# A change to a kernel

A Trainium2 kernel in Tile for eight cores. Each change is traced through the code before it is run; then its result is given, and at the end why.

## The inputs

From the reference program:

~~~python
kernel_name = 'mk_flamingo_gated_d1_seqx_r4_93889f'
~~~

The reference program's inputs, by name, type and shape, before any split over the cores:

~~~text
x: bfloat16 [32, 112, 256]
ctx_512: bfloat16 [32, 375, 128]
g_xattn: bfloat16 [1]
g_ffn: bfloat16 [1]
L0_xattn_Wq: bfloat16 [256, 1024]
L0_xattn_Wk: bfloat16 [128, 1024]
L0_xattn_Wv: bfloat16 [128, 1024]
L0_xattn_Wo: bfloat16 [1024, 256]
L0_xattn_bo: bfloat16 [256]
L0_ffn_router_w: bfloat16 [256, 14]
L0_ffn_rms_w: bfloat16 [14, 256]
L0_ffn_w1: bfloat16 [14, 256, 512]
L0_ffn_w2: bfloat16 [14, 512, 256]
L0_ffn_rms_w_s: bfloat16 [2, 256]
L0_ffn_w1_s: bfloat16 [2, 256, 512]
L0_ffn_w2_s: bfloat16 [2, 512, 256]
~~~

## The kernel

This version passes the check below.

~~~python
import concourse.tile as tile
import concourse.bass as bass
from concourse import mybir
from concourse.masks import make_identity
from concourse.libnrt import PhysicalAddress, logical_to_physical_core_id
from concourse.kernels.custom_comms.operand import get_peer_info
BF = mybir.dt.bfloat16
F32 = mybir.dt.float32
I32 = mybir.dt.int32
AF = mybir.ActivationFunctionType
ALU = mybir.AluOpType
AX = mybir.AxisListType
ET = mybir.EngineType
PSUM = bass.MemoryType.PSUM
NB, NT, D = 4, 112, 256
NTOK = NB * NT
NM, KV = 375, 128
MC = 125
NH, HD = 16, 64
NE, NR, HID = 16, 14, 512
CAP = 128
NBLK = -(-NTOK // CAP)
SL = 2 * NTOK
BLK = 128
NK = SL // BLK
LN_EPS, RMS_EPS, GATE_EPS = 1e-5, 1.1920929e-07, 1e-9
AXES = ("core_a", "core_b", "hbm")
def input_shard_spec():
    return {"x": (AXES, None, None), "ctx_512": (AXES, None, None)}
def kernel(tc, ins, outs):
    nc = tc.nc
    V, A, G, T, SP = nc.vector, nc.scalar, nc.gpsimd, nc.tensor, nc.sync
    out = outs[0]
    with tc.tile_pool(name="const", bufs=1) as cp, tc.tile_pool(name="work", bufs=2) as wp, \
            tc.tile_pool(name="pj", bufs=2, space=PSUM) as pj, \
            tc.manual_schedule(engines={ET.PE, ET.DVE, ET.Activation, ET.Pool}):
        apc = tc.tile_pool(name="att", bufs=1)
        ap = apc.__enter__()
        xt = cp.tile([NT, NB, D], BF, name="xt")
        ct = ap.tile([MC, NB, 3, KV], BF, name="ct")
        wk = ap.tile([128, 1024], BF, name="wk")
        wv = ap.tile([128, 1024], BF, name="wv")
        wq = ap.tile([128, 2, 1024], BF, name="wq")
        gx = cp.tile([128, 2], BF, name="gx")
        bo = cp.tile([128, D], BF, name="bo")
        rtw = cp.tile([128, 2, NR], BF, name="rtw")
        rws = cp.tile([NE, D], BF, name="rws")
        wo = cp.tile([128, 8, D], BF, name="wo")
        w1 = cp.tile([128, NE, 2, HID], BF, name="w1")
        w2 = cp.tile([128, NE, 4, D], BF, name="w2")
        cx = ins["ctx_512"][:, :, :].rearrange("b (p c) d -> p b c d", c=3)
        A.dma_start(out=xt[:], in_=ins["x"][:, :, :].rearrange("b n d -> n b d"))
        SP.dma_start(out=wk[:], in_=ins["L0_xattn_Wk"][:, :])
        A.dma_start(out=ct[:, 0:2], in_=cx[:, 0:2])
        SP.dma_start(out=wv[:], in_=ins["L0_xattn_Wv"][:, :])
        A.dma_start(out=ct[:, 2:4], in_=cx[:, 2:4])
        SP.dma_start(out=wq[:], in_=ins["L0_xattn_Wq"][:, :].rearrange("(k p) f -> p k f", p=128))
        SP.dma_start(out=gx[:, 0:1], in_=ins["g_xattn"][:].rearrange("(a b) -> a b", a=1).to_broadcast([128, 1]))
        SP.dma_start(out=gx[:, 1:2], in_=ins["g_ffn"][:].rearrange("(a b) -> a b", a=1).to_broadcast([128, 1]))
        SP.dma_start(out=bo[:], in_=ins["L0_xattn_bo"][:].rearrange("(a b) -> a b", a=1).to_broadcast([128, D]))
        SP.dma_start(out=rtw[:], in_=ins["L0_ffn_router_w"][:, :].rearrange("(k p) e -> p k e", p=128))
        SP.dma_start(out=rws[0:NR], in_=ins["L0_ffn_rms_w"][:, :])
        SP.dma_start(out=rws[NR:NE], in_=ins["L0_ffn_rms_w_s"][:, :])
        SP.dma_start(out=wo[:], in_=ins["L0_xattn_Wo"][:, :].rearrange("(k p) f -> p k f", p=128))
        for e in [14, 15] + list(range(NR)):
            s1 = ins["L0_ffn_w1"][e] if e < NR else ins["L0_ffn_w1_s"][e - NR]
            s2 = ins["L0_ffn_w2"][e] if e < NR else ins["L0_ffn_w2_s"][e - NR]
            SP.dma_start(out=w1[:, e], in_=s1.rearrange("(k p) f -> p k f", p=128))
            SP.dma_start(out=w2[:, e], in_=s2.rearrange("(k p) f -> p k f", p=128))
        cold = ap.tile([128, 128], BF, name="cold")
        V.memset(cold[:], 0.0)
        ident = cp.tile([128, 128], BF, name="ident")
        make_identity(nc, ident[:])
        A.preload_act_table_set("natural_log_exp_and_others")
        ones = cp.tile([128, 128], BF, name="ones")
        G.memset(ones[:], 1.0)
        mhalf = cp.tile([128, NB], F32, name="mhalf")
        G.memset(mhalf[:], -0.5)
        onef = cp.tile([128, 1], F32, name="onef")
        G.memset(onef[:], 1.0)
        tg = cp.tile([128, 2], F32, name="tg")
        rwf = cp.tile([128, 2, NE], F32, name="rwf")
        load = {"A": 0.0, "V": 0.0}
        def evac(out_, in_, n):
            ca, cv = 0.05 + n * 0.833e-3, 0.07 + n * 1.04e-3
            if load["A"] + ca <= load["V"] + cv:
                load["A"] += ca
                A.copy(out_, in_)
            else:
                load["V"] += cv
                V.tensor_copy(out_, in_)
        xT = ap.tile([128, 2, NTOK], BF, name="xT")
        cT = ap.tile([128, NB * NM], BF, name="cT")
        QT = ap.tile([128, 8, NTOK], BF, name="QT")
        wkT = ap.tile([128, 8, 128], BF, name="wkT")
        QK = ap.tile([128, 2, 8, NTOK], BF, name="QK")
        VT = [ap.tile([MC, 3, NH * HD], BF, name="VT%d" % b) for b in range(NB)]
        xb = cp.tile([NT, NB, D], F32, name="xb")
        x1 = cp.tile([NT, NB, D], F32, name="x1")
        xr = cp.tile([NT, NB, D], BF, name="xr")
        xrT = cp.tile([128, 2, NTOK], BF, name="xrT")
        inv2 = cp.tile([NT, NB], F32, name="inv2")
        oh = cp.tile([NT, NB, 2, NR], BF, name="oh")
        gt = cp.tile([NT, NB, 2, NR], BF, name="gt")
        mask = cp.tile([NT, NB, NR], BF, name="mask")
        gsum = cp.tile([NT, NR], BF, name="gsum")
        gate = cp.tile([NT, NB, 2], F32, name="gate")
        lg = cp.tile([NT, NB, NR], F32, name="lg")
        ex = cp.tile([NT, NB, NR], F32, name="ex")
        m8 = cp.tile([NT, NB, 8], F32, name="m8")
        pos = cp.tile([NT, NB, 2], F32, name="pos")
        off = cp.tile([1, 16], F32, name="off")
        offi = cp.tile([1, 16], I32, name="offi")
        P = cp.tile([NT, NB, SL], BF, name="P")
        PG = cp.tile([NT, NB, SL], BF, name="PG")
        hsh = cp.tile([128, 2, 4, NTOK], BF, name="hsh")
        hs = {e: hsh[:, e - 14] for e in (14, 15)}
        key = cp.tile([1, 2, 32], F32, name="key")
        mvx = cp.tile([NT, NB, 2], F32, name="mvx")
        rsx = cp.tile([NT, NB], F32, name="rsx")
        mv2 = cp.tile([NT, NB, 2], F32, name="mv2")
        big = cp.tile([128, 4 * NT], F32, name="big")
        ok = cp.tile([128, 1], BF, name="ok")
        ci = cp.tile([1, 4], I32, name="ci")
        cw = cp.tile([1, 4], F32, name="cw")
        cf = cp.tile([1, 16], F32, name="cf")
        over = cp.tile([1, NBLK, NR], F32, name="over")
        step = cp.tile([1, NBLK, NR], F32, name="step")
        OT, hj = [None] * NB, []
        def mm(out_, lhsT, rhs, start, stop):
            m = lhsT.shape[-1]
            for r in (slice(0, 64), slice(64, m)):
                T.matmul(out_[r], lhsT[:, r], rhs, start=start, stop=stop, skip_group_check=True)
        def pjt(shape, dt, name):
            return pj.tile(shape, dt, name=name, tag="pj")
        with tc.tile_pool(name="p1", bufs=6, space=PSUM) as p1:
            def p1t(shape, dt, name):
                return p1.tile(shape, dt, name=name, tag="p1")
            def ctx_t(b, eng):
                pt = p1t([128, 3, 128], BF, "ptc")
                for c in range(3):
                    T.transpose(pt[:, c, 0:MC], ct[:, b, c, :], ident[:MC, :MC])
                o = cT[:, b * NM:(b + 1) * NM].rearrange("p (c m) -> p c m", c=3)
                if eng is A:
                    A.copy(o, pt[:, :, 0:MC])
                else:
                    V.tensor_copy(o, pt[:, :, 0:MC])
            def proj_q(j):
                pq = p1t([128, 512], F32, "pq")
                for k in range(2):
                    T.matmul(pq[:, 0:NTOK], wq[:, k, j * 128:(j + 1) * 128], xT[:, k, :], start=(k == 0), stop=(k == 1))
                evac(QT[:, j, :], pq[:, 0:NTOK], NTOK)
            def wk_t(i):
                pt = p1t([128, 4, 128], BF, "ptk")
                for j in range(4):
                    T.transpose(pt[:, j, :], wk[:, (i * 4 + j) * 128:(i * 4 + j + 1) * 128], ident[:])
                evac(wkT[:, i * 4:(i + 1) * 4, :], pt[:], 512)
            def proj_qk(j):
                pq = [p1t([128, 512], F32, "pqk") for o in range(2)]
                for o in range(2):
                    r = slice(o * 64, o * 64 + 64)
                    T.matmul(pq[o][:, 0:NTOK], wkT[r, j, :], QT[r, j, :], start=True, stop=True)
                for o in range(2):
                    evac(QK[:, o, j, :], pq[o][:, 0:NTOK], NTOK)
            def proj_v(b, c, g, p1t=p1t, copy=None):
                pv = p1t([128, 512], F32, "pv")
                (mm if copy else T.matmul)(pv[:MC, :], cT[:, b * NM + c * MC: b * NM + (c + 1) * MC],
                                           wv[:, g * 512:(g + 1) * 512], start=True, stop=True)
                (copy or (lambda o, i: evac(o, i, 512)))(VT[b][:, c, g * 512:(g + 1) * 512], pv[:MC, :])
            def x_t(b, xn):
                pt = p1t([128, 2, NT], BF, "ptx")
                for k in range(2):
                    T.transpose(pt[:, k, :], xn[:, k * 128:(k + 1) * 128], ident[:NT, :NT])
                evac(xT[:, :, b * NT:(b + 1) * NT], pt[:], 2 * NT)
            def warm_up(n):
                pw = p1t([128, 64], F32, "pw")
                for i in range(n):
                    T.matmul(pw[:], cold[:], cold[:, 0:64], start=True, stop=True)
            load["V"] += 0.3
            vs = [(b, c, g) for b in range(NB) for c in range(3) for g in range(2)]
            for b in range(NB):
                st = wp.tile([NT, 6], F32, name="st", bufs=4)
                V.bn_stats(out=st[:], in_=xt[:, b, :])
                V.bn_aggr(out=mvx[:, b, :], in_=st[:])
            G.tensor_scalar_add(rsx[:], mvx[:, :, 1], LN_EPS)
            G.tensor_tensor(rsx[:], rsx[:], mhalf[:NT], op=ALU.pow)
            load["V"] += 2.6
            warm_up(44)
            wk_t(0)
            wk_t(1)
            warm_up(22)
            ctx_t(0, A)
            ctx_t(1, A)
            warm_up(10)
            load["A"] += 0.7
            for v in vs[0:5]:
                proj_v(*v)
            xns = []
            for b in range(NB):
                xn = wp.tile([NT, D], BF, name="xn", bufs=4)
                V.tensor_scalar(xn[:], xt[:, b, :], mvx[:, b, 0:1], rsx[:, b:b + 1], op0=ALU.subtract, op1=ALU.mult)
                xns.append(xn)
            load["V"] += 1.0
            for v in vs[5:9]:
                proj_v(*v)
            for b in range(NB):
                x_t(b, xns[b])
            ctx_t(2, A)
            ctx_t(3, V)
            load["A"] += 0.4
            load["V"] += 0.4
            for v in vs[9:12]:
                proj_v(*v)
            for j in range(8):
                proj_q(j)
                if j:
                    proj_qk(j - 1)
            proj_qk(7)
        euler = cp.tile([NT, NR], F32, name="euler")
        G.memset(euler[:], 2.718281828459045)
        tri = cp.tile([NT, NT], BF, name="tri")
        G.memset(tri[:], 1.0)
        G.affine_select(out=tri[:], in_=tri[:], compare_op=ALU.is_gt, fill=0.0, base=0,
                        pattern=[[1, NT]], channel_multiplier=-1)
        ioti = ap.tile([NT, SL], I32, name="ioti")
        G.iota(ioti[:], pattern=[[1, SL]], base=0, channel_multiplier=0)
        iot = cp.tile([NT, SL], mybir.dt.float16, name="iot")
        G.tensor_copy(iot[:], ioti[:])
        ioe = cp.tile([NT, NR], F32, name="ioe")
        G.tensor_copy(ioe[:], ioti[:, 0:NR])
        G.memset(big[:], 0.0)
        G.memset(cw[:], 0.0)
        G.memset(cf[:], -1e6)
        G.memset(off[:], 0.0)
        G.memset(key[:], -1e6)
        for n in range(NBLK):
            G.memset(step[:, n, :], float(n * CAP))
        A.activation(tg[:], gx[:], AF.Exp, scale=2.0)
        V.tensor_scalar(tg[:], tg[:], 1.0, None, op0=ALU.add)
        V.reciprocal(tg[:], tg[:])
        V.tensor_scalar(tg[:], tg[:], -2.0, 1.0, op0=ALU.mult, op1=ALU.add)
        bog = wp.tile([NT, D], F32, name="bog", bufs=1)
        G.tensor_scalar(bog[:], bo[:NT, :], tg[:NT, 0:1], None, op0=ALU.mult)
        for b in range(NB):
            G.tensor_tensor(xb[:, b, :], bog[:], xt[:, b, :], op=ALU.add)
        py_of = {}
        def out_proj(b, g):
            if g == 0:
                py_of[b] = pjt([128, 512], F32, "py")
            py = py_of[b]
            for j in range(g * 4, g * 4 + 4):
                mm(py[:NT, 0:D], OT[b][:, j, :], wo[:, j, :], start=(j == 0), stop=(j == 7))
            if g == 0:
                return
            V.scalar_tensor_tensor(out=x1[:, b, :], in0=py[:NT, 0:D], scalar=tg[:NT, 0:1], in1=xb[:, b, :],
                                   op0=ALU.mult, op1=ALU.add)
            st = wp.tile([NT, 6], F32, name="st", bufs=4)
            V.bn_stats(out=st[:], in_=x1[:, b, :])
            V.bn_aggr(out=mv2[:, b, :], in_=st[:])
            s = wp.tile([NT, 1], F32, name="s2")
            G.tensor_scalar(s[:], mv2[:, b, 1:2], 1.0 + RMS_EPS, RMS_EPS * LN_EPS, op0=ALU.mult, op1=ALU.add)
            G.tensor_tensor(s[:], s[:], mhalf[:NT, 0:1], op=ALU.pow)
            r = wp.tile([NT, 1], F32, name="r2")
            G.tensor_scalar_add(r[:], mv2[:, b, 1:2], LN_EPS)
            G.tensor_tensor(r[:], r[:], s[:], op=ALU.mult)
            G.tensor_tensor(r[:], r[:], s[:], op=ALU.mult)
            G.tensor_tensor(inv2[:, b:b + 1], r[:], mhalf[:NT, 0:1], op=ALU.pow)
            load["V"] += 0.8
            return s
        def norm2(b, s):
            V.tensor_scalar(xr[:, b, :], x1[:, b, :], mv2[:, b, 0:1], s[:], op0=ALU.subtract, op1=ALU.mult)
            load["V"] += 0.4
        def xr_t(b):
            ptr = pjt([128, 2, NT], BF, "ptr")
            for k in range(2):
                for r in (0, 64):
                    T.transpose(ptr[r:r + 64, k, :], xr[:, b, k * 128 + r:k * 128 + r + 64], ident[:NT, :NT])
            V.tensor_copy(xrT[:, :, b * NT:(b + 1) * NT], ptr[:])
            load["V"] += 0.3
        def choose(lgb, mb, ohb, gtb, maskb):
            ix = wp.tile([NT, 8], mybir.dt.uint32, name="ix")
            ixf = wp.tile([NT, 2], F32, name="ixf")
            V.max_index(out=ix[:], in_max=mb, in_values=lgb)
            V.tensor_copy(ixf[:], ix[:, 0:2])
            i0, i1 = ioe[:].unsqueeze(1).to_broadcast([NT, 2, NR]), ixf[:].unsqueeze(2).to_broadcast([NT, 2, NR])
            V.tensor_tensor(ohb, i0, i1, op=ALU.is_equal)
            V.tensor_tensor(gtb, i0, i1, op=ALU.is_gt)
            V.tensor_tensor(maskb, ohb[:, 0, :], ohb[:, 1, :], op=ALU.add)
        def route(b):
            pl = pjt([NT, NR], F32, "pl")
            for k in range(2):
                mm(pl[:], xrT[:, k, b * NT:(b + 1) * NT], rtw[:, k, :], start=(k == 0), stop=(k == 1))
            V.tensor_copy(lg[:, b, :], pl[:])
            V.max(out=m8[:, b, :], in_=lg[:, b, :])
            choose(lg[:, b, :], m8[:, b, :], oh[:, b], gt[:, b], mask[:, b, :])
            load["V"] += 0.6
        def place():
            with nc.allow_low_precision("small whole numbers"):
                V.tensor_reduce(out=gsum[:], in_=gt[:].rearrange("p b j e -> p e (b j)"), axis=AX.X, op=ALU.add)
            pp = pjt([NT, NB, NR], F32, "pp")
            T.matmul(pp[:], tri[:], mask[:], start=True, stop=False, skip_group_check=True)
            for c in range(NB - 1):
                T.matmul(pp[:, c + 1:, :], ones[:NT, :NT], mask[:, c, :].unsqueeze(1).to_broadcast([NT, NB - 1 - c, NR]),
                         start=False, stop=False, skip_group_check=True)
            T.matmul(pp[:], ones[:NT, :NT], gsum[:].unsqueeze(1).to_broadcast([NT, NB, NR]),
                     start=False, stop=True, skip_group_check=True)
            pm = wp.tile([NT, NB, 2, NR], F32, name="pm", bufs=1)
            V.tensor_tensor(pm[:], oh[:], pp[:].unsqueeze(2).to_broadcast([NT, NB, 2, NR]), op=ALU.mult)
            V.tensor_reduce(out=pos[:], in_=pm[:], axis=AX.X, op=ALU.add)
            return pp
        def offsets(pp):
            V.tensor_scalar(off[:, 0:NR], pp[0:1, 0, :], 0.0, float(SL), op0=ALU.max, op1=ALU.min)
            V.tensor_copy(offi[:, 0:NR], off[:, 0:NR])
        def onehot_a(b, j):
            h = PG[:, b - 2, :]
            A.activation(h, iot[:], AF.Abs, bias=pos[:, b, j:j + 1], scale=-1.0)
            A.activation(h, h, AF.Relu, bias=onef[:NT], scale=-1.0)
            return h
        def onehot(b, out_, gated, half=None):
            if half != 1:
                hj[:] = [wp.tile([NT, SL], BF, name="h%d" % j, bufs=2) for j in range(2)]
            h = hj
            for j in range(2) if half != 1 else ():
                if gated:
                    V.tensor_scalar(h[j][:], iot[:], pos[:, b, j:j + 1], gate[:, b, j:j + 1], op0=ALU.is_equal,
                                    op1=ALU.mult)
                else:
                    V.tensor_scalar(h[j][:], iot[:], pos[:, b, j:j + 1], None, op0=ALU.is_equal)
            if half != 0:
                V.tensor_tensor(out_[:, b, :], h[0][:], h[1][:], op=ALU.add)
            load["V"] += 1.2 if half is None else 0.6
        def gate_exp(b):
            G.tensor_scalar(ex[:, b, :], lg[:, b, :], m8[:, b, 0:1], inv2[:, b:b + 1], op0=ALU.subtract, op1=ALU.mult)
            G.tensor_tensor(ex[:, b, :], euler[:], ex[:, b, :], op=ALU.pow)
        def gates(exb, ohb, gateb, n):
            z = wp.tile([NT, 2, NB], F32, name="z", bufs=1)
            mk = wp.tile([NT, NB, NR], F32, name="mk", bufs=1)
            V.tensor_reduce(out=z[:, 0, 0:n], in_=exb, axis=AX.X, op=ALU.add)
            V.tensor_tensor(mk[:, 0:n], exb, ohb, op=ALU.mult)
            V.tensor_reduce(out=z[:, 1, 0:n], in_=mk[:, 0:n], axis=AX.X, op=ALU.add)
            V.scalar_tensor_tensor(out=z[:, 0, 0:n], in0=z[:, 0, 0:n], scalar=GATE_EPS, in1=z[:, 1, 0:n], op0=ALU.mult,
                                   op1=ALU.add)
            V.tensor_scalar(z[:, 0, 0:n], z[:, 0, 0:n], 1.0, None, op0=ALU.add)
            V.reciprocal(gateb[:, :, 0], z[:, 0, 0:n])
            V.tensor_tensor(gateb[:, :, 1], gateb[:, :, 0], z[:, 1, 0:n], op=ALU.mult)
        def rw_t():
            ptw = pjt([128, 2, NE], BF, "ptw")
            for k in range(2):
                T.transpose(ptw[:, k, :], rws[:, k * 128:(k + 1) * 128], ident[:NE, :NE])
            V.tensor_copy(rwf[:], ptw[:])
        def check_sums():
            t = wp.tile([128, 2], F32, name="ck", bufs=1)
            V.tensor_reduce(out=t[:, 0:1], in_=big[:], axis=AX.X, op=ALU.add)
            V.tensor_reduce(out=t[:NT, 1:2], in_=mv2[:, :, 1], axis=AX.X, op=ALU.add)
            V.scalar_tensor_tensor(out=t[:NT, 0:1], in0=t[:NT, 1:2], scalar=1e-5, in1=t[:NT, 0:1],
                                   op0=ALU.mult, op1=ALU.add)
            V.tensor_scalar(ok[:], t[:, 0:1], 1e25, None, op0=ALU.is_le)
        def check():
            pc = pjt([128, 16], F32, "pc")
            T.matmul(pc[:, 0:1], ones[:], ok[:], start=True, stop=True)
            V.tensor_tensor(cf[:, 0:NR - 1], off[:, 1:NR], off[:, 0:NR - 1], op=ALU.subtract)
            V.tensor_scalar(cf[:, NR - 1:NR], off[:, NR - 1:NR], -1.0, float(SL), op0=ALU.mult, op1=ALU.add)
            V.tensor_scalar(cf[:, 0:NR], cf[:, 0:NR], -float(CAP), None, op0=ALU.add)
            V.tensor_tensor(over[:], cf[:, 0:NR].unsqueeze(1).to_broadcast([1, NBLK, NR]), step[:], op=ALU.is_gt)
            V.tensor_reduce(out=cw[:, 0:1], in_=over[:].rearrange("p a e -> p (a e)"), axis=AX.X, op=ALU.add)
            V.tensor_scalar(cw[:, 1:2], pc[0:1, 0:1], -1.0, 128.0, op0=ALU.mult, op1=ALU.add)
            V.tensor_tensor(cw[:, 2:3], cw[:, 0:1], cw[:, 1:2], op=ALU.add)
            V.tensor_copy(ci[:], cw[:])
        def scale_w1(e, eng=V):
            for k in range(2):
                if eng is A:
                    A.mul(w1[:, e, k, :], w1[:, e, k, :], rwf[:, k, e:e + 1])
                else:
                    eng.tensor_scalar(w1[:, e, k, :], w1[:, e, k, :], rwf[:, k, e:e + 1], None, op0=ALU.mult)
            if eng is V:
                load["V"] += 0.7
        def shared_up(e, b, tag="h"):
            ph = pft(tag, "ph" + tag)
            for j in range(4):
                for k in range(2):
                    T.matmul(ph[:, j * NT:(j + 1) * NT], w1[:, e, k, j * 128:(j + 1) * 128], xrT[:, k, b * NT:(b + 1) * NT],
                             start=(k == 0 and j == 0), stop=(k == 1), skip_group_check=True)
            A.activation(hs[e][:, :, b * NT:(b + 1) * NT], ph[:, 0:4 * NT].rearrange("p (j t) -> p j t", j=4), AF.Silu)
        U = [(b, g, c) for b in range(NB) for g in range(2) for c in range(3)]
        later, late = {}, {}
        def at(i, fn, where=later):
            (where if i < len(U) else later).setdefault(i, []).append(fn)
        with tc.tile_pool(name="pa", bufs=1, space=PSUM, reuse_waits="tile") as pa:
            pt_of, po_of = {}, {}
            def scores(v, defer=False):
                u, o = divmod(v, 2)
                if u >= len(U):
                    return lambda: None
                b, g, c = U[u]
                ps = pa.tile([MC, 4, NT], F32, name="ps", bufs=3)
                mm(ps, cT[:, b * NM + c * MC:b * NM + (c + 1) * MC],
                   QK[:, o, g * 4:(g + 1) * 4, b * NT:(b + 1) * NT], True, True)
                if o == 0:
                    pt_of[u] = wp.tile([MC, 2, 4 * NT], BF, name="pt", bufs=3)
                def exps():
                    A.activation(pt_of[u][:, o, :].rearrange("p (j t) -> p j t", j=4), ps[:], AF.Exp, scale=HD ** -0.5)
                    load["A"] += 0.43
                if defer:
                    return exps
                exps()
            def values(u):
                b, g, c = U[u]
                if c == 0:
                    po_of[b, g] = (pa.tile([128, 4, NT], F32, name="po", bufs=2),
                                   pa.tile([128, 4 * NT], F32, name="pd", bufs=1))
                (po, pd), pt = po_of[b, g], pt_of.pop(u)
                def sums():
                    for o in range(2):
                        r = slice(o * 64, o * 64 + 64)
                        T.matmul(pd[r, :], ones[:MC, 0:64], pt[:, o, :], start=(c == 0), stop=(c == 2),
                                 skip_group_check=True)
                if c:
                    sums()
                for jj in range(4):
                    for o in range(2):
                        h = g * 8 + jj * 2 + o
                        r = slice(o * 64, o * 64 + 64)
                        T.matmul(po[r, jj, :], VT[b][:, c, h * HD:(h + 1) * HD], pt[:, o, jj * NT:(jj + 1) * NT],
                                 start=(c == 0 and jj == 0), stop=(c == 2), skip_group_check=True)
                if c == 0:
                    sums()
            def recip(b, g, between, split):
                if g == 0:
                    OT[b] = wp.tile([128, 8, NT], BF, name="OT")
                rd = wp.tile([128, 4 * NT], F32, name="rd", bufs=3)
                parts = [slice(0, 2 * NT), slice(2 * NT, 4 * NT)] if split else [slice(0, 4 * NT)]
                for r in parts:
                    A.activation(rd[:, r], po_of[b, g][1][:, r], AF.Ln)
                between()
                for i, r in enumerate(parts):
                    A.activation(rd[:, r], rd[:, r], AF.Exp, scale=-1.0)
                    if split:
                        normalise(b, g, rd, (i * 2, i * 2 + 2))
                load["A"] += 0.9
                return rd
            def normalise(b, g, rd, j=(0, 4)):
                V.tensor_tensor(OT[b][:, g * 4 + j[0]:g * 4 + j[1], :], po_of[b, g][0][:, j[0]:j[1], :],
                                rd[:].rearrange("p (j t) -> p j t", j=4)[:, j[0]:j[1], :], op=ALU.mult)
                load["V"] += 0.55
            at(3, rw_t)
            for u, v in zip((0, 1, 2, 3, 4, 5, 6, 8, 9, 11, 14, 15), vs[12:24]):
                at(u, lambda v=v: proj_v(*v, pjt, V.tensor_copy))
            for i, e in enumerate((14, 15)):
                at(5 + i, lambda e=e: scale_w1(e))
            for i, e in enumerate((9, 10, 11, 12, 15, 16, 17, 18, 21, 22)):
                at(e, lambda i=i: scale_w1(i), late)
            box = {}
            for v in range(3):
                scores(v)
            for u, (b, g, c) in enumerate(U):
                for fn in later.pop(u, []):
                    fn()
                scores(2 * u + 3)
                last = scores(2 * u + 4, c == 2)
                values(u)
                for fn in late.pop(u, []):
                    fn()
                if c == 2:
                    rd = recip(b, g, last, u == len(U) - 1)
                    if u < len(U) - 1:
                        at(u + 1, lambda b=b, g=g, rd=rd: normalise(b, g, rd))
                    at(u + 1 + 3 * g, lambda rd=rd: G.tensor_tensor(big[:], big[:], rd[:], op=ALU.add))
                    if g == 1:
                        at(u + 2, lambda b=b: out_proj(b, 0))
                        at(u + 2, lambda b=b: box.update({b: out_proj(b, 1)}), late)
                        at(u + 3, lambda b=b: norm2(b, box[b]), late)
                        at(u + 6 - (b == NB - 1), lambda b=b: xr_t(b))
                        at(u + 8 - (b == NB - 1), lambda b=b: route(b))
                        if b < 2:
                            at(u + 10, lambda b=b: gate_exp(b))
        apc.__exit__(None, None, None)
        with tc.tile_pool(name="pf", bufs=1, space=PSUM, reuse_waits="tile") as pf, \
                tc.tile_pool(name="ffn", bufs=1, reuse_waits="tile") as fp:
            acc = [pf.tile([NT, 2, D], F32, name="acc%d" % i) for i in range(2)]
            def shared_down(b, es=(14, 15)):
                for e in es:
                    for j in range(4):
                        T.matmul(acc[b // 2][:, b % 2, :], hs[e][:, j, b * NT:(b + 1) * NT], w2[:, e, j, :],
                                 start=(e == 14 and j == 0 and b % 2 == 0), stop=False, skip_group_check=True)
            PT = fp.tile([BLK, NK, NTOK], BF, name="PT")
            ysb = fp.tile([BLK, NK, D], BF, name="ysb")
            XT = fp.tile([128, 2, SL + CAP], BF, name="XT")
            yT = fp.tile([128, 2, SL + CAP], BF, name="yT")
            V.memset(XT[:, :, SL:], 0.0)
            hT, pg = {}, {}
            def pft(tag, name):
                return pf.tile([128, 512], F32, name=name, tag=tag, bufs=2)
            def gather(b):
                for i in range(2):
                    for k in range(2):
                        if b == 0:
                            pg[k, i] = pjt([128, 512], F32, "pg") if k else pft("y", "pgy")
                        T.matmul(pg[k, i][:, 0:NTOK], xr[:, b, k * 128:(k + 1) * 128], P[:, b, i * NTOK:(i + 1) * NTOK],
                                 start=(b == 0), stop=(b == NB - 1))
            def gathered():
                for i in range(2):
                    for k in range(2):
                        evac(XT[:, k, i * NTOK:(i + 1) * NTOK], pg[k, i][:, 0:NTOK], NTOK)
            def up(w, o, h):
                ph = pft("h", "ph2")
                for j in range(4):
                    for k in range(2):
                        T.matmul(ph[:, j * CAP:(j + 1) * CAP], w[:, k, j * 128:(j + 1) * 128], XT[:, k, bass.ds(o, CAP)],
                                 start=(k == 0 and j == 0), stop=(k == 1), skip_group_check=True)
                A.activation(h[:], ph[:, 0:4 * CAP].rearrange("p (j c) -> p j c", j=4), AF.Silu)
            def down(w, o, h):
                py = pft("y", "pye")
                for d in range(2):
                    for j in range(4):
                        T.matmul(py[:, d * CAP:(d + 1) * CAP], w[:, j, d * 128:(d + 1) * 128], h[:, j, :],
                                 start=(d == 0 and j == 0), stop=(j == 3), skip_group_check=True)
                V.tensor_copy(yT[:, :, bass.ds(o, CAP)], py[:, 0:2 * CAP].rearrange("p (d c) -> p d c", d=2))
                load["V"] += 0.35
            def pt_t(k):
                pt = pjt([BLK, NTOK], BF, "ptt") if k < 5 else pft("h", "pth")[:].bitcast(BF)[:, 0:NTOK]
                for b in range(NB):
                    T.transpose(pt[:, b * NT:(b + 1) * NT], PG[:, b, k * BLK:(k + 1) * BLK], ident[:NT, :NT])
                evac(PT[:, k, :], pt[:] if k < 5 else pt, NTOK)
            def y_t(k, tag):
                pt = pjt([128, 512], F32, "ptyp") if tag == "p" else pft(tag, "pty" + tag)
                pt = pt[:].bitcast(BF)[:, 0:D]
                for d in range(2):
                    T.transpose(pt[:, d * 128:(d + 1) * 128], yT[:, d, k * BLK:(k + 1) * BLK], ident[:])
                evac(ysb[:, k, :], pt, D)
            left = {}
            for i in sorted(later):
                left[i - len(U)] = later[i]
            def run(i):
                for fn in left.pop(i, []):
                    fn()
            run(0)
            A.preload_act_table_set("silu_and_others")
            shared_up(14, 0)
            shared_up(15, 0)
            shared_up(14, 1, "y")
            shared_up(15, 1, "y")
            run(1)
            shared_down(0)
            shared_up(14, 2)
            shared_up(15, 2)
            run(2)
            gate_exp(2)
            run(3)
            shared_down(1, (14,))
            run(4)
            shared_down(1, (15,))
            run(6)
            gate_exp(3)
            shared_up(14, 3)
            shared_up(15, 3)
            for e in range(10, NR):
                scale_w1(e, G)
            shared_down(2, (14,))
            pp = place()
            assert not left, left.keys()
            onehot(0, P, False)
            offsets(pp)
            for b in range(1, NB):
                if b < 2:
                    onehot(b, P, False)
                else:
                    h = [onehot_a(b, 0), PG[:, b, :]]
                    V.tensor_scalar(h[1], iot[:], pos[:, b, 1:2], None, op0=ALU.is_equal)
                    V.tensor_tensor(P[:, b, :], h[0], h[1], op=ALU.add)
            shared_down(2, (15,))
            shared_down(3)
            gather(0)
            _, offs = nc.values_load_multi_w_load_instructions(
                offi[0:1, 0:NR], engines=[ET.PE, ET.DVE], min_val=0, max_val=SL,
                skip_runtime_bounds_check_because="clamped to 0 .. SL by offsets()")
            gather(1)
            gather(2)
            gather(3)
            load["A"] = load["V"] = 0.0
            gathered()
            for e in range(NR):
                hT[e] = wp.tile([128, 4, CAP], BF, name="hT", bufs=3)
                up(w1[:, e], offs[e], hT[e])
                load["A"] += 0.48
                if e:
                    down(w2[:, e - 1], offs[e - 1], hT[e - 1])
                if e == 0:
                    gates(ex[:], oh[:, :, 1, :], gate, NB)
                if 1 <= e <= 8:
                    onehot((e - 1) // 2, PG, True, (e - 1) % 2)
                if e == 9:
                    check_sums()
                    load["A"] = load["V"] = 0.0
                if e == 11:
                    check()
                if e >= 10:
                    pt_t(e - 10)
            down(w2[:, NR - 1], offs[NR - 1], hT[NR - 1])
            for k in range(4, NK):
                pt_t(k)
            for k in range(NK):
                y_t(k, "ypyhpyh"[k])
            def at1(t, i):
                return t[:, bass.ds(i, 1)].rearrange("p a d -> p (a d)")
            def at2(t, i):
                return t[:, bass.ds(i, 1)].rearrange("p a j d -> p (a j d)")
            def more(sp):
                mx8 = sp.tile([1, 8], F32, name="mx8")
                ix8 = sp.tile([1, 8], mybir.dt.uint32, name="ix8")
                ixf = sp.tile([1, 4], F32, name="ixf1")
                oh1 = sp.tile([1, 2, 32], F32, name="oh1")
                ei = sp.tile([1, 2], I32, name="ei")
                V.max(out=mx8[:], in_=key[:, 0, :])
                V.max_index(out=ix8[:], in_max=mx8[:], in_values=key[:, 0, :])
                V.tensor_copy(ixf[:, 0:1], ix8[:, 0:1])
                V.tensor_scalar(oh1[:, 0], iot[0:1, 0:32], ixf[:, 0:1], None, op0=ALU.is_equal)
                V.tensor_tensor(oh1[:, 1], key[:, 1], oh1[:, 0], op=ALU.mult)
                V.tensor_reduce(out=ixf[:, 1:2], in_=oh1[:, 1], axis=AX.X, op=ALU.add)
                V.tensor_copy(ei[:, 1:2], ixf[:, 1:2])
                V.tensor_scalar(ixf[:, 2:3], ixf[:, 0:1], 16.0, -16.0, op0=ALU.is_ge, op1=ALU.mult)
                V.tensor_tensor(ixf[:, 2:3], ixf[:, 2:3], ixf[:, 0:1], op=ALU.add)
                V.tensor_copy(ei[:, 0:1], ixf[:, 2:3])
                V.tensor_scalar(oh1[:, 1], oh1[:, 0], -float(CAP), None, op0=ALU.mult)
                V.tensor_tensor(key[:, 1], key[:, 1], oh1[:, 1], op=ALU.add)
                V.tensor_scalar(oh1[:, 1, 0:16], oh1[:, 1, 0:16], 1e6, None, op0=ALU.mult)
                V.tensor_tensor(key[:, 0], key[:, 0], oh1[:, 1], op=ALU.add)
                e = nc.values_load(ei[0:1, 0:1], min_val=0, max_val=NR - 1)
                o = nc.values_load(ei[0:1, 1:2], min_val=0, max_val=SL)
                w1e = sp.tile([128, 2, HID], BF, name="w1e")
                w2e = sp.tile([128, 4, D], BF, name="w2e")
                SP.dma_start(out=w1e[:], in_=w1[:, bass.ds(e, 1)].rearrange("p a k f -> p (a k) f"))
                SP.dma_start(out=w2e[:], in_=w2[:, bass.ds(e, 1)].rearrange("p a k f -> p (a k) f"))
                h2 = sp.tile([128, 4, CAP], BF, name="h2")
                up(w1e, o, h2)
                down(w2e, o, h2)
            def keys():
                V.tensor_copy(key[:, 0, 16:], cf[:])
                V.tensor_tensor(key[:, 1, 16:], cf[:], off[:], op=ALU.add)
            def redo_batch(sp, b, wks, wvs, wqs, zero):
                cs = sp.tile([MC, 3, KV], BF, name="cs")
                SP.dma_start(out=cs[:], in_=cx[:, bass.ds(b, 1)].rearrange("p a c d -> p (a c) d"))
                cTs = sp.tile([128, NM], BF, name="cTs")
                xs = sp.tile([NT, D], BF, name="xs")
                xTs = sp.tile([128, 2, NT], BF, name="xTs")
                st1 = sp.tile([NT, 4], F32, name="st1")
                pc = pjt([128, 3, 128], BF, "pcs")
                for c in range(3):
                    T.transpose(pc[:, c, 0:MC], cs[:, c, :], ident[:MC, :MC])
                V.tensor_copy(cTs[:].rearrange("p (c m) -> p c m", c=3), pc[:, :, 0:MC])
                V.tensor_copy(st1[:, 0:2], at1(mvx, b))
                V.tensor_copy(st1[:, 2:3], rsx[:, bass.ds(b, 1)])
                V.tensor_scalar(xs[:], at1(xt, b), st1[:, 0:1], st1[:, 2:3], op0=ALU.subtract, op1=ALU.mult)
                px = pjt([128, 2, NT], BF, "pxs")
                for k in range(2):
                    T.transpose(px[:, k, :], xs[:, k * 128:(k + 1) * 128], ident[:NT, :NT])
                V.tensor_copy(xTs[:], px[:])
                py = acc[0][:, 0, :]
                T.matmul(py, zero[:, 0:NT], zero[:, 0:D], start=True, stop=False, skip_group_check=True)
                with tc.For_i(0, 8) as j:
                    wj = sp.tile([128, 5, D], BF, name="wj")
                    V.tensor_copy(wj[:, 0, 0:128], wks[:, bass.ds(j * 128, 128)])
                    for k in range(2):
                        V.tensor_copy(wj[:, 1 + k, 0:128], wqs[:, k, bass.ds(j * 128, 128)])
                    V.tensor_copy(wj[:, 3, 0:128], wvs[:, bass.ds(j * 128, 128)])
                    Vj = sp.tile([MC, 3, 128], BF, name="Vj")
                    pv = pjt([MC, 3, 128], F32, "pvs")
                    for c in range(3):
                        T.matmul(pv[:, c, :], cTs[:, c * MC:(c + 1) * MC], wj[:, 3, 0:128], start=(c == 0), stop=(c == 2),
                                 skip_group_check=True)
                    V.tensor_copy(Vj[:], pv[:])
                    Kj = sp.tile([128, NM], BF, name="Kj")
                    Qj = sp.tile([128, NT], BF, name="Qj")
                    pk = pft("h", "pks")
                    T.matmul(pk[:, 0:NM], wj[:, 0, 0:128], cTs[:], start=True, stop=True)
                    V.tensor_copy(Kj[:], pk[:, 0:NM])
                    pq = pft("y", "pqs")
                    for k in range(2):
                        T.matmul(pq[:, 0:NT], wj[:, 1 + k, 0:128], xTs[:, k, :], start=(k == 0), stop=(k == 1))
                    V.tensor_copy(Qj[:], pq[:, 0:NT])
                    ob = sp.tile([NT, 2, HD], BF, name="obj")
                    for o in range(2):
                        r = slice(o * 64, o * 64 + 64)
                        ps = pft("h", "pss")
                        T.matmul(ps[:NT, 0:NM], Qj[r, :], Kj[r, :], start=True, stop=True)
                        mx = sp.tile([NT, 2], F32, name="mx")
                        V.tensor_reduce(out=mx[:, 0:1], in_=ps[:NT, 0:NM], axis=AX.X, op=ALU.max)
                        V.tensor_scalar(mx[:, 0:1], mx[:, 0:1], -(HD ** -0.5), None, op0=ALU.mult)
                        pr = sp.tile([NT, NM], BF, name="pr")
                        A.activation(pr[:], ps[:NT, 0:NM], AF.Exp, bias=mx[:, 0:1], scale=HD ** -0.5,
                                     accum_out=mx[:, 1:2])
                        pt = pjt([128, 3, 128], BF, "pts")
                        for c in range(3):
                            T.transpose(pt[:MC, c, 0:NT], pr[:, c * MC:(c + 1) * MC], ident[:NT, :NT])
                        prT = sp.tile([MC, 3, NT], BF, name="prT")
                        V.tensor_copy(prT[:], pt[:MC, :, 0:NT])
                        po = pft("y", "pos")
                        for c in range(3):
                            T.matmul(po[:NT, 0:HD], prT[:, c, :], Vj[:, c, r], start=(c == 0), stop=(c == 2))
                        V.reciprocal(mx[:, 1:2], mx[:, 1:2])
                        V.tensor_scalar(ob[:, o, :], po[:NT, 0:HD], mx[:, 1:2], None, op0=ALU.mult)
                    V.tensor_copy(wj[:, 4, :], at1(wo, j))
                    pt = pjt([128, NT], BF, "pto")
                    T.transpose(pt[:], ob[:].rearrange("p a d -> p (a d)"), ident[:NT, :NT])
                    oj = sp.tile([128, NT], BF, name="oj")
                    V.tensor_copy(oj[:], pt[:])
                    T.matmul(py, oj[:], wj[:, 4, :], start=False, stop=False, skip_group_check=True)
                x1b = sp.tile([NT, D], F32, name="x1b")
                V.scalar_tensor_tensor(out=x1b[:], in0=py, scalar=tg[:NT, 0:1], in1=at1(xb, b),
                                       op0=ALU.mult, op1=ALU.add)
                V.tensor_copy(at1(x1, b), x1b[:])
                st = sp.tile([NT, 6], F32, name="st6")
                V.bn_stats(out=st[:], in_=x1b[:])
                V.bn_aggr(out=st1[:, 0:2], in_=st[:])
                rr = sp.tile([NT, 3], F32, name="rr")
                G.tensor_scalar(rr[:, 0:1], st1[:, 1:2], 1.0 + RMS_EPS, RMS_EPS * LN_EPS, op0=ALU.mult, op1=ALU.add)
                G.tensor_tensor(rr[:, 0:1], rr[:, 0:1], mhalf[:NT, 0:1], op=ALU.pow)
                G.tensor_scalar_add(rr[:, 1:2], st1[:, 1:2], LN_EPS)
                G.tensor_tensor(rr[:, 1:2], rr[:, 1:2], rr[:, 0:1], op=ALU.mult)
                G.tensor_tensor(rr[:, 1:2], rr[:, 1:2], rr[:, 0:1], op=ALU.mult)
                G.tensor_tensor(rr[:, 1:2], rr[:, 1:2], mhalf[:NT, 0:1], op=ALU.pow)
                xrb = sp.tile([NT, D], BF, name="xrb")
                V.tensor_scalar(xrb[:], x1b[:], st1[:, 0:1], rr[:, 0:1], op0=ALU.subtract, op1=ALU.mult)
                V.tensor_copy(at1(xr, b), xrb[:])
                ptr = pjt([128, 2, NT], BF, "ptr2")
                for k in range(2):
                    T.transpose(ptr[:, k, :], xrb[:, k * 128:(k + 1) * 128], ident[:NT, :NT])
                V.tensor_copy(xTs[:], ptr[:])
                V.tensor_copy(xrT[:, :, bass.ds(b * NT, NT)], ptr[:])
                pl = pjt([NT, NR], F32, "pl2")
                for k in range(2):
                    T.matmul(pl[:], xTs[:, k, :], rtw[:, k, :], start=(k == 0), stop=(k == 1))
                lgb = sp.tile([NT, 2, NR], F32, name="lgb")
                mxb = sp.tile([NT, 8], F32, name="mxb")
                V.tensor_copy(lgb[:, 0, :], pl[:])
                V.max(out=mxb[:], in_=lgb[:, 0, :])
                ohb = sp.tile([NT, 2, 2, NR], BF, name="ohb")
                mkb = sp.tile([NT, NR], BF, name="mkb")
                choose(lgb[:, 0, :], mxb[:], ohb[:, 0], ohb[:, 1], mkb[:])
                V.tensor_copy(at2(oh, b), ohb[:, 0].rearrange("p j e -> p (j e)"))
                V.tensor_copy(at2(gt, b), ohb[:, 1].rearrange("p j e -> p (j e)"))
                V.tensor_copy(at1(mask, b), mkb[:])
                V.tensor_scalar(lgb[:, 0, :], lgb[:, 0, :], mxb[:, 0:1], rr[:, 1:2], op0=ALU.subtract, op1=ALU.mult)
                A.activation(lgb[:, 1, :], lgb[:, 0, :], AF.Exp)
                V.tensor_copy(at1(ex, b), lgb[:, 1, :])
            def redo(sp):
                wks = sp.tile([128, 1024], BF, name="wks")
                wvs = sp.tile([128, 1024], BF, name="wvs")
                wqs = sp.tile([128, 2, 1024], BF, name="wqs")
                SP.dma_start(out=wks[:], in_=ins["L0_xattn_Wk"][:, :])
                SP.dma_start(out=wvs[:], in_=ins["L0_xattn_Wv"][:, :])
                SP.dma_start(out=wqs[:], in_=ins["L0_xattn_Wq"][:, :].rearrange("(k p) f -> p k f", p=128))
                zero = sp.tile([128, 512], BF, name="zero")
                V.memset(zero[:], 0.0)
                with tc.For_i(0, NB) as b:
                    redo_batch(sp, b, wks, wvs, wqs, zero)
                with tc.For_i(0, 4) as j:
                    for e in (14, 15):
                        wj = sp.tile([128, 2, 128], BF, name="wj1")
                        V.tensor_copy(wj[:], w1[:, e, :, bass.ds(j * 128, 128)])
                        ph = pft("h", "phr")
                        for k in range(2):
                            T.matmul(ph[:, 0:NTOK], wj[:, k, :], xrT[:, k, :], start=(k == 0), stop=(k == 1))
                        A.activation(at1(hs[e], j), ph[:, 0:NTOK], AF.Silu)
                for i in range(2):
                    T.matmul(acc[i][:].rearrange("p a d -> p (a d)"), zero[:, 0:NT], zero[:], start=True, stop=False,
                             skip_group_check=True)
                hq = sp.tile([128, 2, 4, NT], BF, name="hq")
                w2q = sp.tile([128, 4, D], BF, name="w2q")
                with tc.For_i(0, 2) as e:
                    V.tensor_copy(w2q[:], w2[:, bass.ds(e + 14, 1)].rearrange("p a k f -> p (a k) f"))
                    with tc.For_i(0, 2) as q:
                        for i in range(2):
                            V.tensor_copy(hq[:, i], hsh[:, bass.ds(e, 1), :, bass.ds(q * NT + 2 * i * NT, NT)].rearrange(
                                "p a j t -> p (a j) t"))
                            for k in range(4):
                                T.matmul(acc[i][:, bass.ds(q, 1), :].rearrange("p a d -> p (a d)"), hq[:, i, k, :],
                                         w2q[:, k, :], start=False, stop=False, skip_group_check=True)
                offsets(place())
                gates(ex[:], oh[:, :, 1, :], gate, NB)
                for b in range(NB):
                    onehot(b, P, False)
                for k in range(2):
                    for i in range(2):
                        pg[k, i] = pjt([128, 512], F32, "pg") if k else pft("y", "pgy")
                        T.matmul(pg[k, i][:], zero[:, 0:128], zero[:], start=True, stop=False, skip_group_check=True)
                with tc.For_i(0, NB) as b:
                    Pb = sp.tile([NT, SL], BF, name="Pb")
                    xrb = sp.tile([NT, D], BF, name="xrc")
                    V.tensor_copy(Pb[:], at1(P, b))
                    V.tensor_copy(xrb[:], at1(xr, b))
                    for k in range(2):
                        for i in range(2):
                            T.matmul(pg[k, i][:, 0:NTOK], xrb[:, k * 128:(k + 1) * 128], Pb[:, i * NTOK:(i + 1) * NTOK],
                                     start=False, stop=False, skip_group_check=True)
                gathered()
                for b in range(NB):
                    onehot(b, PG, True)
                with tc.For_i(0, NK) as k:
                    pgk = sp.tile([NT, NB, BLK], BF, name="pgk")
                    V.tensor_copy(pgk[:], PG[:, :, bass.ds(k * BLK, BLK)])
                    pt = pjt([BLK, NTOK], BF, "ptt")
                    for b in range(NB):
                        T.transpose(pt[:, b * NT:(b + 1) * NT], pgk[:, b, :], ident[:NT, :NT])
                    V.tensor_copy(at1(PT, k), pt[:])
                check()
                V.tensor_scalar(key[:, 0, 0:NR], ioe[0:1, :], -1e3, 1e6, op0=ALU.mult, op1=ALU.add)
                V.tensor_copy(key[:, 1, 0:NR], off[:, 0:NR])
                V.tensor_scalar(cw[:, 0:1], cw[:, 0:1], float(NR), None, op0=ALU.add)
                V.tensor_copy(ci[:], cw[:])
            r = nc.values_load(ci[0:1, 2:3], min_val=0, max_val=1 << 12)
            with tc.If(r > 0):
                with tc.tile_pool(name="slow", bufs=1) as sp:
                    r = nc.values_load(ci[0:1, 1:2], min_val=0, max_val=128)
                    with tc.If(r > 0):
                        redo(sp)
                    keys()
                    r = nc.values_load(ci[0:1, 0:1], min_val=0, max_val=NR * NBLK)
                    with tc.For_i(0, r):
                        more(sp)
                    with tc.For_i(0, NK) as k:
                        yk = sp.tile([128, 2, BLK], BF, name="yk")
                        V.tensor_copy(yk[:], yT[:, :, bass.ds(k * BLK, BLK)])
                        pt = pjt([128, 512], F32, "ptyp")[:].bitcast(BF)[:, 0:D]
                        for d in range(2):
                            T.transpose(pt[:, d * 128:(d + 1) * 128], yk[:, d, :], ident[:])
                        V.tensor_copy(at1(ysb, k), pt)
            ob2 = [fp.tile([NT, D], BF, name="ob2%d" % b) for b in range(NB)]
            every = [fp.tile([NT, 8, D], BF, name="every%d" % b) for b in range(NB)]
            with tc.collective(replica_groups=[list(range(8))], shared_outs=[t[:] for t in every], sems=NB) as cc:
                for b in (0, 2, 1, 3):
                    for k in range(NK):
                        T.matmul(acc[b // 2][:, b % 2, :], PT[:, k, b * NT:(b + 1) * NT], ysb[:, k, :],
                                 start=False, stop=(k == NK - 1), skip_group_check=True)
                    V.scalar_tensor_tensor(out=ob2[b][:], in0=acc[b // 2][:, b % 2, :], scalar=tg[:NT, 1:2],
                                           in1=x1[:, b, :], op0=ALU.mult, op1=ALU.add)
                for arm in tc.SwitchCoreId(engines=[ET.Pool, ET.SP], n=512):
                    rank = arm.logical % 8
                    chip = [PhysicalAddress.from_phys(logical_to_physical_core_id(arm.logical - rank + r, arm.node_id_4),
                                                      node_id=arm.node_id_4) for r in range(8)]
                    to = get_peer_info(arm.pa, chip[0])
                    for b in (0, 2, 1, 3):
                        cc.remote_dma(every[b][:, rank, :], ob2[b][:], remote_sem=cc.sems[b], pid=to.peer_pid,
                                      routing_id=to.peer_routing_id, dma_engine_mask=to.peer_dma_mask)
                    if rank == 0:
                        for b in (0, 2, 1, 3):
                            n = sum(bin(get_peer_info(c, chip[0]).peer_dma_mask).count("1") for c in chip)
                            cc.wait_inc(cc.sems[b], n, acquire=[every[b][:]])
                            SP.dma_start(out=out[:, :, :].rearrange("(r b) n d -> b n r d", b=NB)[b], in_=every[b][:])
~~~

## The check

Each version is built for the chip and then run in the instruction-level simulator with its race detector on. The run must end, and the outputs must be finite and agree with the reference within bounds. A version can fail by a data race, a semaphore race, a deadlock, NaN or inf, wrong values, a read of memory that it has not written, or a refusal by the build. The simulator fills memory that was never written with NaN and refuses most reads of bytes that still belong to an earlier tile. Tile gives a tile its slot at its first write; tiles of one tag take their slots in the order in which the code first writes them, while other ready work may be reordered; a deadlock over slots is found when the kernel is built.

## Change 1, to the kernel above

~~~diff
--- before.py
+++ after.py
@@ -18,7 +18,7 @@
 MC = 125
 NH, HD = 16, 64
 NE, NR, HID = 16, 14, 512
-CAP = 128
+CAP = 48
 NBLK = -(-NTOK // CAP)
 SL = 2 * NTOK
 BLK = 128
@@ -188,7 +188,7 @@
             warm_up(44)
             wk_t(0)
             wk_t(1)
-            warm_up(22)
+            warm_up(28)
             ctx_t(0, A)
             ctx_t(1, A)
             warm_up(10)
@@ -311,11 +311,9 @@
         def offsets(pp):
             V.tensor_scalar(off[:, 0:NR], pp[0:1, 0, :], 0.0, float(SL), op0=ALU.max, op1=ALU.min)
             V.tensor_copy(offi[:, 0:NR], off[:, 0:NR])
-        def onehot_a(b, j):
-            h = PG[:, b - 2, :]
+        def onehot_a(h, b, j):
             A.activation(h, iot[:], AF.Abs, bias=pos[:, b, j:j + 1], scale=-1.0)
             A.activation(h, h, AF.Relu, bias=onef[:NT], scale=-1.0)
-            return h
         def onehot(b, out_, gated, half=None):
             if half != 1:
                 hj[:] = [wp.tile([NT, SL], BF, name="h%d" % j, bufs=2) for j in range(2)]
@@ -543,6 +541,7 @@
             shared_down(0)
             shared_up(14, 2)
             shared_up(15, 2)
+            V.memset(yT[:], 0.0)
             run(2)
             gate_exp(2)
             run(3)
@@ -559,22 +558,21 @@
             pp = place()
             assert not left, left.keys()
             onehot(0, P, False)
+            for b in range(1, NB):
+                h = [PG[:, b - 2, :], PG[:, b, :]] if b > 1 else [wp.tile([NT, SL], BF, name="h%d" % j, bufs=2)[:]
+                                                                  for j in range(2)]
+                onehot_a(h[0], b, 0)
+                V.tensor_scalar(h[1], iot[:], pos[:, b, 1:2], None, op0=ALU.is_equal)
+                V.tensor_tensor(P[:, b, :], h[0], h[1], op=ALU.add)
             offsets(pp)
-            for b in range(1, NB):
-                if b < 2:
-                    onehot(b, P, False)
-                else:
-                    h = [onehot_a(b, 0), PG[:, b, :]]
-                    V.tensor_scalar(h[1], iot[:], pos[:, b, 1:2], None, op0=ALU.is_equal)
-                    V.tensor_tensor(P[:, b, :], h[0], h[1], op=ALU.add)
             shared_down(2, (15,))
             shared_down(3)
             gather(0)
+            gather(1)
+            gather(2)
             _, offs = nc.values_load_multi_w_load_instructions(
                 offi[0:1, 0:NR], engines=[ET.PE, ET.DVE], min_val=0, max_val=SL,
                 skip_runtime_bounds_check_because="clamped to 0 .. SL by offsets()")
-            gather(1)
-            gather(2)
             gather(3)
             load["A"] = load["V"] = 0.0
             gathered()
~~~

### Trace

1. The hunks in order.
 - `CAP` 128→48. It sets `NBLK`, `step`, `over`, `XT`, `yT`, `hT`, `h2`, the PSUM columns in `up`/`down`, and the arithmetic of `check`, `keys` and `more`.
 - `warm_up(22)`→`warm_up(28)`: more matmuls into `pw`, tag p1.
 - `onehot_a` takes its target `h` as an argument.
 - A new `V.memset(yT[:], 0.0)` before `run(2)`.
 - The P loop moves before `offsets(pp)`; b=1 now uses ACT and `wp` tiles h0/h1; `gather(1)` and `gather(2)` move before the register loads.

2. Shapes under CAP=48. `NBLK` = ceil(448/48) = 10, so `step` and `over` are [1,10,14], 560 bytes against 224 each. `XT` and `yT` become [128,2,944], and `hT` shrinks from 1024 to 384 bytes per buffer. In `up`, j*48 to (j+1)*48 ends at column 192 of 512; in `down`, d*48 ends at 96. Both stay in one bank, and the single start at j=0,k=0 (or d=0,j=0) clears that bank before the other columns overwrite. The offset clamp is SL=896, and 896+48=944 is the last legal end. Space falls by more than it grows.

3. Does a 48-wide fast window leave wrong columns? There are 448·2 = 896 assignments over 14 experts, a mean of 64, so overflow is the normal case. For a count of 30 at offset 100, the window is 100..147 and spills 18 columns into the next expert. That expert's window starts at 130 and ends at 177, and `down(e)` runs in expert order on DVE, so the spill is overwritten. A count of 100 leaves columns off+48..off+99 to the slow path.

4. Are those columns unwritten when `y_t` reads them? `y_t` transposes all of `yT[:, d, k*BLK:...]` before the `tc.If`. The new memset covers all 944 columns and precedes every `down` on DVE, with the writes tracked on the tile. The stale zeros reach `ysb` only provisionally: the If branch rewrites `at1(ysb, k)` for all seven k after `more`.

5. Is the slow path right for 48? `cf` = count−48. For a count of 100, cf=52; `over` is true for steps 0 and 48, so two trips. `keys` puts 52 in `key[:,0]` and off+52 in `key[:,1]`. Trip one runs [off+52, off+100); `oh1[:,1]` = −48 then gives cf 4 and start off+4. Trip two runs [off+4, off+52). With the fast window [off, off+48) the segment is covered. Without redo, every start is above off since only positive keys are consumed, and every window ends at or below off+count, so no window touches a neighbour. For a count of 48, cf=0 and `is_gt` 0 is false. For 49, one trip at off+1.

6. Can key order or bounds go wrong? The sum over experts equals the number of positive keys taken in descending order, so the last trip takes the last positive one. Entries 0..15 stay at −1e6 without redo, and cf[14:16] is −1e6. Total trips are below 896/48 ≈ 19, under `NR * NBLK` = 140, and `ci[2]` is under 4096. With redo, keys 1e6−1e3·i drop by 48e6 once, well below the others, as intended. The start `off+cf` is within 0..SL.

7. Do the loop bodies in `more` get executed safely now? Weights are copied by SP from `w1`/`w2` into `w1e`/`w2e` with the runtime e in 0..13. All 14 `w1` slices were scaled before the fast path. `up`/`down` use the same pft tags, and Tile tracks their accesses; the For back edge is a full barrier. `h2` is [128,4,48], matching `up`. Nothing printed in this body assumes 128 except `BLK`, which is separate.

8. Does the early `yT` memset wait on something behind itself? `yT` lies in "ffn", possibly over bytes of the closed "att" pool. The last readers there are `scores`/`values` for u=23 on PE, issued before `run(0)`. None of them waits for a DVE instruction after the memset. `normalise` of the last group is in `run(0)`, ahead on DVE. No cycle appears.

9. The P loop. For b=1, `wp.tile(... name="h%d" % j, bufs=2)[:]` joins the tags h0/h1; `onehot(0, P, False)` took one slot of each, and b=1 takes the next. ACT writes h[0] wholly (`Abs`, then `Relu` in place), DVE writes h[1] wholly, and DVE adds them. The ACT→DVE wait follows from the tile. For b=2 the scratch is PG[0], PG[2]; for b=3 PG[1], PG[3]: disjoint, fully written first. Later gated `onehot` writes into PG come after on DVE.

10. Is ACT's one-hot exact? 1−|iot−pos| is 1 at equality and at most 0 elsewhere for whole numbers. Rounding a difference of 1 or more to bf16 never drops it below 1, so Relu gives exact 0. `onehot_a` gives no return value, and the one call site uses none.

11. `offsets(pp)` now trails the loop on DVE while `pp` holds a pj slot. The next pj claims are in `gather(0)`, k=1, two tiles. The one landing on `pp`'s slot waits on PE for `offsets`. DVE reaches `offsets` after ACT finishes three `onehot_a` pairs; ACT has only earlier Silu work fed by earlier PE matmuls. Neither needs `gather`. No cycle.

12. The gathers before the loads read `xr` and `P[:, b]`, with no register in their addresses. Starts remain b==0 and stops b==3, in four separate banks. The loads follow `offsets` through `offi` and precede the first `up`. The six extra `warm_up` matmuls only overwrite `pw`, which nobody reads.

13. Forecast: no fault found. The riskiest new access is `y_t` reading `yT` columns beyond the 48-wide windows. `V.memset(yT[:], 0.0)` closes the unwritten read, and `more` followed by the `at1(ysb, k)` rewrite closes the values. What remains is that the slow loop becomes the usual path, though its lines trace correctly.

Verdict before the run: it passes the check (chance of passing: 82 in 100).

### Result

The version passed the check.

## Why change 1 passed

A near version produced NaN or inf:

~~~text
concourse.bass_interp.WorkerFailure: Worker process crashed during simulation: 3 (exit code 1), 4 (exit code 1), 8 (exit code 1)
Worker 3 raised bass_rust.NonfiniteError: ptyh_1943 has 512 nan elements, 1.5625%
(The other workers' errors are in this exception's `raised`, and on stderr.)
~~~

From that version to this one:

~~~diff
--- before.py
+++ after.py
@@ -189,5 +189,5 @@
             wk_t(0)
             wk_t(1)
-            warm_up(22)
+            warm_up(28)
             ctx_t(0, A)
             ctx_t(1, A)
@@ -312,9 +312,7 @@
             V.tensor_scalar(off[:, 0:NR], pp[0:1, 0, :], 0.0, float(SL), op0=ALU.max, op1=ALU.min)
             V.tensor_copy(offi[:, 0:NR], off[:, 0:NR])
-        def onehot_a(b, j):
-            h = PG[:, b - 2, :]
+        def onehot_a(h, b, j):
             A.activation(h, iot[:], AF.Abs, bias=pos[:, b, j:j + 1], scale=-1.0)
             A.activation(h, h, AF.Relu, bias=onef[:NT], scale=-1.0)
-            return h
         def onehot(b, out_, gated, half=None):
             if half != 1:
@@ -544,4 +542,5 @@
             shared_up(14, 2)
             shared_up(15, 2)
+            V.memset(yT[:], 0.0)
             run(2)
             gate_exp(2)
@@ -560,20 +559,19 @@
             assert not left, left.keys()
             onehot(0, P, False)
+            for b in range(1, NB):
+                h = [PG[:, b - 2, :], PG[:, b, :]] if b > 1 else [wp.tile([NT, SL], BF, name="h%d" % j, bufs=2)[:]
+                                                                  for j in range(2)]
+                onehot_a(h[0], b, 0)
+                V.tensor_scalar(h[1], iot[:], pos[:, b, 1:2], None, op0=ALU.is_equal)
+                V.tensor_tensor(P[:, b, :], h[0], h[1], op=ALU.add)
             offsets(pp)
-            for b in range(1, NB):
-                if b < 2:
-                    onehot(b, P, False)
-                else:
-                    h = [onehot_a(b, 0), PG[:, b, :]]
-                    V.tensor_scalar(h[1], iot[:], pos[:, b, 1:2], None, op0=ALU.is_equal)
-                    V.tensor_tensor(P[:, b, :], h[0], h[1], op=ALU.add)
             shared_down(2, (15,))
             shared_down(3)
             gather(0)
+            gather(1)
+            gather(2)
             _, offs = nc.values_load_multi_w_load_instructions(
                 offi[0:1, 0:NR], engines=[ET.PE, ET.DVE], min_val=0, max_val=SL,
                 skip_runtime_bounds_check_because="clamped to 0 .. SL by offsets()")
-            gather(1)
-            gather(2)
             gather(3)
             load["A"] = load["V"] = 0.0
~~~

With `CAP = 48` the fast windows need not cover `yT`: 896 assignments over 14 experts average 64. An expert with 49 or more leaves columns from off+48 unwritten until `more` runs. But `y_t` transposes every 128-column block of `yT` before `tc.If(r > 0)`.

`V.memset(yT[:], 0.0)` keeps that early read right. It is before every `down` on the same engine, so the zeros only fill the gaps. They are provisional: the If branch runs `more`, then rewrites all blocks through `V.tensor_copy(at1(ysb, k), pt)`.

The near version lacks this line. Its message names `ptyh`, the tile from `pft(tag, "pty" + tag)`, so the block is k=3 or k=6. The view is 128 × 256 = 32768 values and 512 is 1.5625% of it. The message does not say which values they are, so it does not give the number of uncovered columns. Over all of `yT`, 14 windows of 48 cover at most 672 of the 896 columns, so at least 224 are uncovered. The deciding rule, that memory never written holds NaN, is the check's, and the message shows it. The other differing hunks write no `yT`.

With `CAP = 128` no memset stood there. Windows of 128 likely covered the inputs, but the pass does not show it; the counts are not printed. What the near version gives on a chip is not run; there the early bytes would be replaced by the branch.

The trace in hindsight. The forecast was right. Step 4 decided it: it saw `y_t` reading columns beyond the windows before the `tc.If`, and named the memset and the `at1(ysb, k)` rewrite that close it. Step 5's windows recount correctly: for count 100, [off, off+48), [off+4, off+52) and [off+52, off+100).

Step 8 is false in "`normalise` of the last group is in `run(0)`". For u=23 `split` is true, so `recip` itself calls `normalise`, and `at(u + 1, ...)` is skipped because it needs `u < len(U) - 1`. The conclusion of no cycle stands, since that work comes earlier still on DVE. Step 7 is wrong in "except `BLK`": the body of `more` has no `BLK`, and the 128s printed there are partition counts. Its conclusion stands.

The pass settles the doubt in step 13 about the slow loop for these inputs, and the slot question of step 11.

To carry over. When a capacity is cut so that fast windows no longer cover a buffer, check every full-width read of that buffer that precedes the overflow path, and find the line that first writes the uncovered columns.
